# A change to a kernel

A Trainium2 kernel in raw Bass. Each change is traced through the code before it is run; then its result is given, and at the end why.

## The inputs

From the reference program:

~~~python
kernel_name = 'mk_adaln_ffn_d1_seqx_r2_c5e9a0'
~~~

The reference program's inputs, by name, type and shape:

~~~text
x: float32 [8, 512, 2048]
itok_B_6_15: int32 [8]
L0_cond_base_weight: float32 [2048, 2048]
L0_cond_base_bias: float32 [2048]
L0_cond_lora_A_w: float32 [32, 16, 2048]
L0_cond_lora_B_w: float32 [32, 2048, 16]
L0_ffn_Wq: float32 [64, 2048]
L0_ffn_Wr: float32 [48, 64]
L0_ffn_aux_keys: float32 [512, 64]
L0_ffn_aux_values: float32 [512, 2048]
L0_ffn_Wvd: float32 [128, 2048]
L0_ffn_Wvu: float32 [2048, 128]
L0_ffn_Wu1: float32 [512, 2048]
L0_ffn_bu1: float32 [512]
L0_ffn_Wu2: float32 [1, 512]
L0_ffn_bu2: float32 [1]
L0_ffn_gate_w1: float32 []
L0_ffn_gate_bias: float32 []
L0_ffn_log_rel: float32 [512]
~~~

## The kernel

This version passes the check below. Parts that the changes do not touch are left out, as marked.

~~~python
import concourse.bass as bass
from concourse import mybir
from contextlib import ExitStack
P = 128
D = 2048
KT = D // P
NB = 8
S = 512
TT = S // P
RANK = 16
REP = 3
KL = REP * 2 * RANK
BOT = 64
RDIM = 48
SLOTS = 512
VB = 128
FU = D // 4
FT = FU // P
NTOK = NB * S
WCOL = D + BOT
WHALF = D // 2
NXR = 8
NTILES = NB * KT
SENTINEL = -3.0e38
MASKED = -1.0e30
# ... lines 26 to 45 left out
):
    f32 = mybir.dt.float32
    f32r = mybir.dt.float32r
    ALU = mybir.AluOpType
    ACT = mybir.ActivationFunctionType
    AX = mybir.AxisListType
    h_dram = nc.dram_tensor("h_dram", (NB, KT, P, S), f32, kind="Internal").ap()
    r_dram = nc.dram_tensor("r_dram", (NB, KT, P, S), f32, kind="Internal").ap()
    ctx = ExitStack()
    with ctx:
        def sb(name, shape, dt=f32):
            return ctx.enter_context(nc.sbuf_tensor(name, shape, dt))
        def sem(name):
            return ctx.enter_context(nc.semaphore(name))
        def wait(eng, semaphore, value):
            if isinstance(value, int) and value <= 0:
                return
            eng.wait_ge(semaphore, value)
        xh = sb("xh", [P, KT, S], f32r)
        xl = sb("xl", [P, KT, S], f32r)
        xraw = sb("xraw", [P, NXR, S])
        wraw = sb("wraw", [P, 2, WHALF + BOT])
        wsp = sb("wsp", [P, 2, 2 * WCOL], f32r)
        ids_sb = sb("ids_sb", [1, NB], mybir.dt.int32)
        a_raw = sb("a_raw", [P, KT, RANK])
        a_sp = sb("a_sp", [P, KT, REP, 2, RANK], f32r)
        b_raw = sb("b_raw", [KL, S])
        b_sp = sb("b_sp", [KL, TT, S], f32r)
        ax_sp = sb("ax_sp", [KL, S], f32r)
        stage = sb("stage", [P, 4, S])
        h_sp = sb("h_sp", [P, 2, 2, S], f32r)
        sq = sb("sq", [P, S])
        sum_h = sb("sum_h", [P, S])
        sum_hh = sb("sum_hh", [P, S])
        qa = sb("qa", [P, S], f32r)
        qb = sb("qb", [P, S], f32r)
        rep = sb("rep", [P, S])
        att = sb("att", [P, S])
        wt_sp = sb("wt_sp", [P, 2, TT, P], f32r)
        g_a = sb("g_a", [P, SLOTS], f32r)
        g_b = sb("g_b", [P, SLOTS], f32r)
        k_a = sb("k_a", [P, SLOTS], f32r)
        k_b = sb("k_b", [P, SLOTS], f32r)
        v_sp = sb("v_sp", [P, 2, TT, VB], f32r)
        z_all = sb("z_all", [P, NB, S])
        ident = sb("ident", [P, P])
        ones = sb("ones", [P, P])
        bias_sb = sb("bias_sb", [P, KT])
        bu1_sb = sb("bu1_sb", [P, FT])
        wu2_sb = sb("wu2_sb", [P, FT])
# ... lines 96 to 118 left out
        diag = sum_hh
        zg = sq
        z_sp = wsp[:, 1, 0:2 * S].rearrange("p (a s) -> p a s", a=2)
        wvu_hi = wsp[:, 0, 0:D]
        wvu_lo = wsp[:, 0, WCOL + BOT:WCOL + BOT + D]
        r_last = [xraw[:, 4 + o, :] for o in range(4)] + [xraw[:, o, :] for o in range(4)] \
            + [z_all[:, b, :] for b in range(NB - 1)] + [rep[:]]
        h_in = xraw[:, 0:4, :]
        r_in = xraw[:, 4:8, :]
        wvd_sb = z_all[:, 4:8, :].rearrange("p b (k v) -> p (b k) v", v=VB)
        values_in = z_all[:, 0:4, :]
        keys_sb = stage[0:BOT, 0, :]
        rk_sb = stage[0:RDIM, 1, :]
        wr_sb = stage[0:RDIM, 2, 0:BOT]
        wrt_sb = stage[0:BOT, 3, 0:RDIM]
        bank = [ctx.enter_context(nc.psum_tensor(f"bank{i}", [P, 512], f32)) for i in range(8)]
        main_ps = bank[0:2]
        q_ps, lora_ps, sc_ps, at_ps, wt_ps, z_ps = bank[2:8]
        stat_ps = z_ps[:, P:P + 2 * TT]
        aux_last = [bank[4], bank[5], bank[0], bank[1]]
        u_ps = [bank[0], bank[1], bank[3], bank[2]]
        aux_ps = bank[4:6]
        gate_ps = bank[6]
        learned_ps = bank[7][:, 0:TT]
        mean_ps = bank[7][:, 8:9]
        ids_in = sem("ids_in")
        keys_in = sem("keys_in")
        small_in = sem("small_in")
        wvd_in = sem("wvd_in")
        values_ready = [sem(f"values_ready{i}") for i in range(4)]
# ... lines 149 to 154 left out
        setup_act = sem("setup_act")
        setup_dve = sem("setup_dve")
        vslice_used = sem("vslice_used")
        xh_ready = sem("xh_ready")
# ... lines 159 to 163 left out
        al_ready = sem("al_ready")
        bh_ready = sem("bh_ready")
        bl_ready = sem("bl_ready")
        lora_done = sem("lora_done")
        axh_ready = sem("axh_ready")
        ax_ready = sem("ax_ready")
        main_done = sem("main_done")
        h_ready = sem("h_ready")
        sq_ready = sem("sq_ready")
# ... lines 173 to 192 left out
        wt_done = sem("wt_done")
        wth_ready = sem("wth_ready")
        wtl_ready = sem("wtl_ready")
        z_done = sem("z_done")
        z_ready = sem("z_ready")
        mstep = sem("mstep")
        ln_ready = sem("ln_ready")
# ... lines 200 to 214 left out
        SUB = ALU.subtract
        TOPK_STEPS = 5
        GATE_STEPS = 9
        LATE_SLICE = 12
        WVU_STEPS = (6, 9)
        QUERY_STEP = [4, 4, 5, 5]
        AUX_AT = {k: [] for k in range(KT)}
        for i in range(KT):
            AUX_AT[6 + i // 2 if i < 14 else i - 1].append(i)
        STEP_OF = {o: k for k, os in AUX_AT.items() for o in os}
        block = ctx.enter_context(nc.Block())
        @block.sync
        def _(sp):
            sp.dma_start(ids_sb[:], ids).then_inc(ids_in, 16)
            def load_x(b, k):
                sp.dma_start(xraw[:, k % NXR, :], x[b, k]).then_inc(raw_in[k % NXR], 16)
            def load_w(tile, half):
                n0, n1 = (0, WHALF) if half == 0 else (WHALF, WCOL)
                sp.dma_start(wraw[:, half, 0:n1 - n0], w[tile, :, n0:n1]).then_inc(w_in[half], 16)
            def adapter(b):
                return sp.value_load(ids_sb[0:1, bass.ds(b, 1)], min_val=0, max_val=lora_a.shape[0] - 1)
            def load_b(b, c):
                which = adapter(b)
                wait(sp, bl_ready, b * TT + c)
                for r in range(2 * REP):
                    sp.dma_start(b_raw[r * RANK:(r + 1) * RANK, :], lora_b[which, c]).then_inc(b_in, 16)
            for k in range(NXR // 2):
                load_x(0, k)
# ... lines 243 to 253 left out
            load_b(0, 0)
            sp.dma_start(keys_sb, keys_t).then_inc(keys_in, 16)
            sp.dma_start(wr_sb, wr).then_inc(keys_in, 16)
            sp.dma_start(wrt_sb, wr_t).then_inc(keys_in, 16)
            sp.dma_start(rep[BOT:BOT + 1, :], log_rel).then_inc(keys_in, 16)
            sp.dma_start(rep[96:97, :], log_rel).then_inc(keys_in, 16)
            sp.dma_start(bias_sb[:], base_bias).then_inc(small_in, 16)
            sp.dma_start(bu1_sb[:], bu1).then_inc(small_in, 16)
            sp.dma_start(wu2_sb[:], wu2).then_inc(small_in, 16)
            for dst, src in ((bu2_sb, bu2), (gw_sb, gate_w1), (gb_sb, gate_bias)):
                sp.dma_start(dst[:], src.broadcast_to([P, 1])).then_inc(small_in, 16)
            def row(b, last, values=False):
                for o in range(KT):
                    n = b * KT + o
                    if values:
                        if o == 0:
                            sp.dma_start(wvd_sb, wvd_t).then_inc(wvd_in, 16)
                        wait(sp, vslice_used, o - 4 + 1)
                        sp.dma_start(values_in[:, o % 4, :], values_t[o]).then_inc(values_ready[o % 4], 16)
                    tile = (o + 1) % KT if not (last and o == KT - 1) else KT
                    for half in range(2):
                        wait(sp, wl_ready, 2 * n + half + 1)
                        load_w(tile, half)
                    if o == 1 and not last:
                        which = adapter(b + 1)
                        wait(sp, al_ready, b + 1)
                        sp.dma_start(a_raw[:], lora_a[which]).then_inc(a_in, 16)
                    if o % TT == 1 and not (last and o > KT - TT):
                        load_b(b + (o // TT + 1) // TT, (o // TT + 1) % TT)
                    if o == 2:
                        for k in range(NXR):
                            wait(sp, xl_ready, b * KT + k + NXR + 1)
                            load_x(b + 1, k)
                for k in range(NXR, KT):
                    wait(sp, xl_ready, (b + 1) * KT + k - NXR + 1)
                    load_x(b + 1, k)
# ... lines 290 to 312 left out
            def row2(c, h_row, r_row):
                for k in range(KT):
                    if h_row:
                        if isinstance(c, int) and c == 0 and k < 4:
                            sp.wait_ge(xl_ready, NB * KT + 8 + k + 1)
                        else:
                            wait(sp, hl_ready, NTILES + c * KT + k - 4 + 1)
                        sp.dma_start(h_in[:, k % 4, :], h_dram[c, k]).then_inc(raw_in[k % 4], 16)
                    if r_row:
                        for o in range(KT):
                            if (k == 4 if o < 4 else k == min(KT - 1, STEP_OF[o - 4] + 3)):
                                load_r(c - 1, o)
# ... lines 325 to 337 left out
        def _(pool):
            filled = ((ones[:], 1.0), (ident[:], 0.0), (qb[BOT:P, :].bitcast(f32), 1.0),
                      (g_b[BOT:P, :].bitcast(f32), 0.0), (k_b[BOT:P, :].bitcast(f32), 0.0))
            for i, (tile, value) in enumerate(filled):
                wait(pool, consts, i)
                pool.memset(tile, value).then_inc(consts, 1)
            pool.wait_ge(consts, 5)
            pool.affine_select(out=ident[:], in_=ident[:], compare_op=ALU.not_equal, fill=1.0, base=0,
                               pattern=[[-1, P]], channel_multiplier=1).then_inc(consts, 1)
        @block.scalar
        def _(act):
            def to_hi(dst, src):
                return act.activation(dst, src, ACT.Copy)
            def split_x_hi(b, k):
                wait(act, raw_in[k % NXR], 16 * (2 * b + k // NXR + 1))
                wait(act, x_used, (b - 1) * KT + k + 1)
                wait(act, r_ready, (b - 1) * KT + k + 1)
                to_hi(xh[:, k, :], xraw[:, k % NXR, :]).then_inc(xh_ready, 1)
            def split_w_hi(m, slot, halves):
                for half in halves:
                    n = WHALF + half * BOT
                    wait(act, w_in[half], 16 * (m + 1))
                    if half == 0:
                        wait(act, h_used, m - 1)
                    to_hi(wsp[:, slot, half * WHALF:half * WHALF + n], wraw[:, half, 0:n])\
                        .then_inc(wh_ready, 1)
            def split_a_hi(b):
                wait(act, a_in, 16 * (b + 1))
                wait(act, lora_done, b)
                for r in range(REP):
                    last = to_hi(a_sp[:, :, r, 0, :], a_raw[:])
                last.then_inc(ah_ready, 1)
            def exp_tile(i):
                wait(act, topk, TOPK_STEPS * (i + 1))
                act.activation(att[:], att[:], ACT.Exp, bias=nmax[:], accum_out=esum[:])\
                    .then_inc(exp_ready, 1)
            def wt_hi(i):
                wait(act, wt_done, i + 1)
                wait(act, z_done, i)
                to_hi(wt_sp[:, 0, :, :], wt_ps[:].rearrange("p (s t) -> p s t", s=TT))\
                    .then_inc(wth_ready, 1)
            def z_copy(b, t):
                wait(act, z_done, b * TT + t + 1)
                act.activation(z_all[:, b, t * P:(t + 1) * P], z_ps[:, 0:P], ACT.Copy)\
                    .then_inc(z_ready, 1)
            def query_hi(b):
                wait(act, h_used, (b + 1) * KT)
                wait(act, wgt_ready, b * TT)
                wait(act, wt_done, b * TT)
                act.activation(att[0:BOT, :], q_ps[BOT:P, :], ACT.Copy).then_inc(qt_ready, 1)
                wait(act, qf_ready, b + 1)
                wait(act, scores_done, b * TT)
                act.activation(qa[0:BOT, :], rep[0:BOT, :], ACT.Copy).then_inc(qh_ready, 1)
                act.activation(qb[0:BOT, :], rep[0:BOT, :], ACT.Copy).then_inc(qh_ready, 1)
            def router_key_product():
                act.wait_ge(setup_pe, 1)
                act.activation(rk_sb, main_ps[1][0:RDIM, :], ACT.Copy).then_inc(setup_act, 1)
            def factors_hi():
                act.wait_ge(keys_in, 80)
                act.wait_ge(setup_pe, 2)
                act.activation(att[0:BOT, :], q_ps[0:BOT, :], ACT.Copy, scale=float(RDIM) ** -0.5)
                act.activation(sq[0:BOT, :], keys_sb, ACT.Copy, scale=float(BOT) ** -0.5)\
                    .then_inc(setup_act, 1)
                act.wait_ge(setup_act, 2)
                act.wait_ge(consts, 6)
                for dst_a, dst_b, src in ((g_a, g_b, att), (k_a, k_b, sq)):
                    to_hi(dst_a[0:BOT, :], src[0:BOT, :])
                    to_hi(dst_a[BOT:P, :], src[0:BOT, :])
                    to_hi(dst_b[BOT:BOT + 1, :], rep[BOT:BOT + 1, :])
                    to_hi(dst_b[96:97, :], rep[96:97, :]).then_inc(setup_act, 1)
                act.wait_ge(small_in, 96)
                act.activation(gb_half[:], gb_sb[:], ACT.Copy, scale=0.5)
                act.activation(gw_half[:], gw_sb[:], ACT.Copy, scale=0.5)
                act.activation(bu2_half[:], bu2_sb[:], ACT.Copy, scale=0.5)
            def values_hi():
                act.wait_ge(vslice_used, KT)
                for s in range(TT):
                    last = to_hi(v_sp[:, 0, s, :], bank[4 + s][:, 0:VB])
                last.then_inc(setup_act, 1)
            act.wait_ge(consts, 1)
            act.activation(nmax[:], ones[:, 0:1], ACT.Copy)
            for k in range(KT):
                split_x_hi(0, k)
# ... lines 421 to 424 left out
            def store_h(b, o):
                act.dma_start(h_dram[b, o], stage[:, o % 2, :]).then_inc(h_out[o % 2], 16)
            def store_r(b, o):
                wait(act, r_ready, b * KT + o + 1)
                act.dma_start(r_dram[b, o], stage[:, 2 + o % 2, :]).then_inc(r_out[o % 2], 16)
            def row(b, first, last):
                wait(act, lora_done, b + 1)
                wait(act, main_done, b * KT)
                to_hi(ax_sp[:], lora_ps[0:KL, :]).then_inc(axh_ready, 1)
                for o in range(KT):
                    n = b * KT + o
                    t = o // TT
                    if not first and o % TT == 3:
                        wt_hi((b - 1) * TT + t)
                    if o == KT - 1:
                        for k in range(LATE_SLICE if last else KT - 1):
                            split_x_hi(b + 1, k)
                    if o % TT == 0:
                        wait(act, b_in, 2 * REP * 16 * (b * TT + t + 1))
                        wait(act, main_done, b * KT)
                        to_hi(b_sp[:, t, :], b_raw[:]).then_inc(bh_ready, 1)
                    if o < KT - 1:
                        split_w_hi(n + 1, (o + 1) % 2, (0, 1))
                    if o == 0 and not first:
                        query_hi(b - 1)
                    if not first and o % TT == 1:
                        exp_tile((b - 1) * TT + t)
                    if o == 2 and not last:
                        split_a_hi(b + 1)
                    if first and o == 0:
                        factors_hi()
                    slot = o % 2
                    wait(act, main_done, n + 1)
                    wait(act, hl_ready, n - 1)
                    wait(act, h_out[slot], 16 * (b * (KT // 2) + o // 2))
                    act.activation(stage[:, slot, :], main_ps[slot][:], ACT.Identity,
                                   bias=bias_sb[:, o:o + 1]).then_inc(h_ready, 1)
                    wait(act, h_used, n - 1)
                    wait(act, h_ready, n + 1)
                    to_hi(h_sp[:, slot, 0, :], stage[:, slot, :]).then_inc(hh_ready, 1)
                    if o == KT - 1 and not last:
                        split_w_hi(n + 1, 0, (0,))
                        split_x_hi(b + 1, KT - 1)
                        split_w_hi(n + 1, 0, (1,))
                    wait(act, s2_ready, n)
                    if first and o == 0:
                        act.wait_ge(setup_dve, 2)
                    act.activation(sq[:], stage[:, slot, :], ACT.Square).then_inc(sq_ready, 1)
                    store_h(b, o)
                    if o > 0:
                        store_r(b, o - 1)
                    if not first and o % TT == 3:
                        z_copy(b - 1, t)
                store_r(b, KT - 1)
            row(0, True, False)
            values_hi()
            row(1, False, False)
            with act.Fori(2, NB - 1) as b:
                row(b, False, False)
            row(NB - 1, False, True)
            def h_hi(c, k):
                m = c * KT + k
                wait(act, raw_in[k % 4], 16 * (2 * (NB + 1) + c * (KT // 4) + k // 4 + 1))
                wait(act, h_used, NTILES + m - 1)
                to_hi(h_sp[:, k % 2, 0, :], h_in[:, k % 4, :]).then_inc(hh_ready, 1)
            def gelus(c):
                wait(act, acc_step, c * FT)
# ... lines 492 to 498 left out
            def store_out(c, o):
                wait(act, out_ready, c * KT + o + 1)
                act.dma_start(out[c, o], stage[:, o % 4, :]).then_inc(out_in[o % 4], 16)
            def gate_act(c, k):
                if k == 2:
                    wait(act, learned_done, c + 1)
                    wait(act, gate_step, GATE_STEPS * c)
                    act.activation(sg[:], learned_ps, ACT.Tanh, bias=bu2_half[:], scale=0.5)\
                        .then_inc(tanh_ready, 1)
                if k == 3:
                    wait(act, gate_step, GATE_STEPS * c + 5)
                    act.activation(gt[:], un[:], ACT.Tanh, bias=gb_half[:], scale=gw_half[:])\
                        .then_inc(tanh_ready, 1)
                if k == 5:
                    wait(act, zg_ready, c + 1)
                    wait(act, aux_done, c * KT)
                    to_hi(z_sp[:, 0, :], zg[:]).then_inc(zgh_ready, 1)
            def row2(c, u_row, aux_row, first=False):
                for k in range(KT):
                    if u_row:
                        h_hi(c, k)
                    if first:
                        if k == 0:
                            query_hi(NB - 1)
                        if k < KT - LATE_SLICE:
                            split_x_hi(NB, LATE_SLICE + k)
                        if k in WVU_STEPS:
                            split_w_hi(NTILES, 0, (WVU_STEPS.index(k),))
                        if k % 3 == 1 and k > 1:
                            wt_hi((NB - 1) * TT + k // 3 - 1)
                        if k % 3 == 2 and k > 2:
                            z_copy(NB - 1, k // 3 - 1)
                        if k % 3 == 2 and k < 12:
                            exp_tile((NB - 1) * TT + k // 3)
                        if k == 14:
                            wait(act, mstep, 4)
                            act.activation(norm_t[:], var_t[:], ACT.Ln, bias=1.0).then_inc(ln_ready, 1)
                    if aux_row:
                        if k == 0:
                            gelus(c - 1)
                        gate_act(c - 1, k)
                        for o in AUX_AT[k]:
                            if o > 0:
                                store_out(c - 1, o - 1)
                if aux_row:
                    store_out(c - 1, KT - 1)
# ... lines 545 to 550 left out
        def _(dve):
            def lo(dst, src, hi):
                return dve.tensor_tensor(dst, src, hi.bitcast(f32), SUB)
            def split_x_lo(b, k):
                wait(dve, xh_ready, b * KT + k + 1)
                lo(xl[:, k, :], xraw[:, k % NXR, :], xh[:, k, :]).then_inc(xl_ready, 1)
            def split_w_lo(m, slot, halves=(0, 1)):
                if 0 in halves:
                    wait(dve, wh_ready, 2 * m + 1)
                    lo(wsp[:, slot, WCOL + BOT:WCOL + BOT + WHALF], wraw[:, 0, 0:WHALF],
                       wsp[:, slot, 0:WHALF]).then_inc(wl_ready, 1)
                if 1 in halves:
                    wait(dve, wh_ready, 2 * m + 2)
                    lo(wsp[:, slot, WCOL:WCOL + BOT], wraw[:, 1, WHALF:WHALF + BOT], wsp[:, slot, D:WCOL])
                    lo(wsp[:, slot, WCOL + BOT + WHALF:2 * WCOL], wraw[:, 1, 0:WHALF],
                       wsp[:, slot, WHALF:D]).then_inc(wl_ready, 1)
            def split_a_lo(b):
                wait(dve, ah_ready, b + 1)
                for r in range(REP):
                    last = lo(a_sp[:, :, r, 1, :], a_raw[:], a_sp[:, :, r, 0, :])
                last.then_inc(al_ready, 1)
            def carry():
                dve.memset(carrier[:], 0.0)
            def top_eight(i):
                selected(i)
                masked(i)
            def selected(i):
                wait(dve, scores_done, i + 1)
                carry()
                dve.max(top8[:], sc_ps[:]).then_inc(topk, 1)
                wait(dve, topk, TOPK_STEPS * i + 1)
                carry()
                dve.match_replace(rep[:], top8[:], sc_ps[:], SENTINEL).then_inc(topk, 1)
            def masked(i):
                wait(dve, topk, TOPK_STEPS * i + 2)
                dve.tensor_scalar(rep[:], rep[:], SENTINEL, MASKED, ALU.not_equal, ALU.mult)\
                    .then_inc(topk, 1)
                wait(dve, topk, TOPK_STEPS * i + 3)
                wait(dve, wt_done, i)
                dve.tensor_tensor(att[:], at_ps[:], rep[:], ALU.add).then_inc(topk, 1)
                wait(dve, topk, TOPK_STEPS * i + 4)
                dve.tensor_reduce(nmax[:], att[:], AX.X, ALU.max, negate=True).then_inc(topk, 1)
            def normalise(i):
                wait(dve, exp_ready, i + 1)
                dve.reciprocal(rsum[:], esum[:]).then_inc(rsum_ready, 1)
                wait(dve, rsum_ready, i + 1)
                dve.tensor_scalar(att[:], att[:], rsum[:], None, ALU.mult).then_inc(wgt_ready, 1)
            def wt_lo(i):
                wait(dve, wth_ready, i + 1)
                lo(wt_sp[:, 1, :, :], wt_ps[:].rearrange("p (s t) -> p s t", s=TT), wt_sp[:, 0, :, :])\
                    .then_inc(wtl_ready, 1)
            def query_lo(b):
                wait(dve, qt_ready, b + 1)
                dve.tensor_tensor(rep[0:BOT, :], q_ps[0:BOT, :], att[0:BOT, :], ALU.add)\
                    .then_inc(qf_ready, 1)
                wait(dve, qh_ready, 2 * b + 1)
                wait(dve, qf_ready, b + 1)
                lo(qa[BOT:P, :], rep[0:BOT, :], qa[0:BOT, :]).then_inc(qab_ready, 1)
            def copy_stats(b):
                wait(dve, stats_done, b + 1)
                dve.tensor_copy(stats[:, b, :, :], stat_ps.rearrange("p (a t) -> p a t", a=2))\
                    .then_inc(stats_ready, 1)
            def factors_lo():
                dve.wait_ge(setup_act, 3)
                lo(g_b[0:BOT, :], att[0:BOT, :], g_a[0:BOT, :])
                lo(g_b[96:97, :], rep[96:97, :], g_b[96:97, :]).then_inc(setup_dve, 1)
                dve.wait_ge(setup_act, 4)
                lo(k_b[0:BOT, :], sq[0:BOT, :], k_a[0:BOT, :])
                lo(k_b[96:97, :], rep[96:97, :], k_b[96:97, :]).then_inc(setup_dve, 1)
            def values_lo():
                dve.wait_ge(setup_act, 5)
                for s in range(TT):
                    last = lo(v_sp[:, 1, s, :], bank[4 + s][:, 0:VB], v_sp[:, 0, s, :])
                last.then_inc(setup_dve, 1)
            for k in range(KT):
                split_x_lo(0, k)
                if k == 2:
                    split_a_lo(0)
            split_w_lo(0, 0)
            def row(b, first, last):
                wait(dve, axh_ready, b + 1)
                lo(ax_sp[2 * RANK:4 * RANK, :], lora_ps[2 * RANK:4 * RANK, :],
                   ax_sp[2 * RANK:4 * RANK, :]).then_inc(ax_ready, 1)
                for o in range(KT):
                    n = b * KT + o
                    t = o // TT
                    slot = o % 2
                    if not first and o % TT == 1:
                        top_eight((b - 1) * TT + t)
                    if not first and o % TT == 3:
                        wt_lo((b - 1) * TT + t)
                    if o == KT - 1:
                        for k in range(LATE_SLICE if last else KT - 1):
                            split_x_lo(b + 1, k)
                    if o % TT == 0:
                        wait(dve, bh_ready, b * TT + t + 1)
                        lo(b_sp[4 * RANK:KL, t, :], b_raw[4 * RANK:KL, :], b_sp[4 * RANK:KL, t, :])\
                            .then_inc(bl_ready, 1)
                    if o < KT - 1:
                        split_w_lo(n + 1, (o + 1) % 2)
                    if o == 0 and not first:
                        copy_stats(b - 1)
                        query_lo(b - 1)
                    if not first and o % TT == 1:
                        normalise((b - 1) * TT + t)
                    if o == 2 and not last:
                        split_a_lo(b + 1)
                    if first and o == 0:
                        factors_lo()
                    h_tile = stage[:, slot, :]
                    r_tile = stage[:, 2 + slot, :]
                    wait(dve, h_ready, n + 1)
                    wait(dve, r_out[slot], 16 * (b * (KT // 2) + o // 2))
                    dve.tensor_tensor(r_tile, h_tile, xl[:, o, :].bitcast(f32), ALU.add)\
                        .then_inc(rx_ready, 1)
                    wait(dve, rx_ready, n + 1)
                    dve.tensor_tensor(r_tile, r_tile, xh[:, o, :].bitcast(f32), ALU.add)\
                        .then_inc(r_ready, 1)
                    if o == KT - 1 and not last:
                        split_w_lo(n + 1, 0, (0,))
                        split_x_lo(b + 1, KT - 1)
                    if o == 0:
                        wait(dve, stats_done, b)
                        dve.tensor_copy(sum_h[:], h_tile).then_inc(s1_ready, 1)
                    else:
                        wait(dve, s1_ready, n)
                        dve.tensor_tensor(sum_h[:], sum_h[:], h_tile, ALU.add).then_inc(s1_ready, 1)
                    wait(dve, hh_ready, n + 1)
                    lo(h_sp[:, slot, 1, :], h_tile, h_sp[:, slot, 0, :]).then_inc(hl_ready, 1)
                    if o == KT - 1 and not last:
                        split_w_lo(n + 1, 0, (1,))
                    wait(dve, sq_ready, n + 1)
                    if o == 0:
                        dve.tensor_copy(sum_hh[:], sq[:]).then_inc(s2_ready, 1)
                    else:
                        wait(dve, s2_ready, n)
                        dve.tensor_tensor(sum_hh[:], sum_hh[:], sq[:], ALU.add).then_inc(s2_ready, 1)
            row(0, True, False)
            values_lo()
# ... lines 690 to 713 left out
            def gate_dve(c, k):
# ... lines 715 to 751 left out
                if k == 4:
                    wait(dve, gate_done, c + 1)
                    wait(dve, zgl_ready, c)
                    dve.tensor_tensor(zg[:], gate_ps[:], z_all[:, c, :], ALU.mult).then_inc(zg_ready, 1)
                if k == 5:
                    wait(dve, zgh_ready, c + 1)
                    lo(z_sp[:, 1, :], zg[:], z_sp[:, 0, :]).then_inc(zgl_ready, 1)
            def add_out_last(o):
                c = NB - 1
# ... lines 761 to 775 left out
            def row2(c, u_row, aux_row, first=False):
                for k in range(KT):
                    if u_row:
                        m = NTILES + c * KT + k
                        wait(dve, hh_ready, m + 1)
                        lo(h_sp[:, k % 2, 1, :], h_in[:, k % 4, :], h_sp[:, k % 2, 0, :])\
                            .then_inc(hl_ready, 1)
                    if first:
                        if k == 0:
                            copy_stats(NB - 1)
                            query_lo(NB - 1)
                        if k < KT - LATE_SLICE:
                            split_x_lo(NB, LATE_SLICE + k)
                        if k == 3:
                            variances()
                        if k in WVU_STEPS:
                            split_w_lo(NTILES, 0, (WVU_STEPS.index(k),))
                        if k % 3 == 1 and k > 1:
                            wt_lo((NB - 1) * TT + k // 3 - 1)
                        if k % 3 == 1 and k < 12:
                            selected((NB - 1) * TT + k // 3)
                        if k % 3 == 2 and k < 12:
                            masked((NB - 1) * TT + k // 3)
                        if k % 3 == 0 and k > 0 and k < 13:
                            normalise((NB - 1) * TT + k // 3 - 1)
                        if k == 15:
                            mean_of_logs()
                            for i in range(2):
                                dve.wait_ge(h_out[i], 16 * NTILES // 2)
                                dve.wait_ge(r_out[i], 16 * NTILES // 2)
                    if aux_row:
                        gate_dve(c - 1, k)
                        for o in AUX_AT[k]:
                            if u_row:
                                add_out(c - 1, o)
                            else:
                                add_out_last(o)
# ... lines 813 to 818 left out
        def _(pe):
            def router_keys():
                pe.wait_ge(keys_in, 80)
                pe.matmul(main_ps[1][0:RDIM, :], wrt_sb, keys_sb, start=True, stop=True)\
                    .then_inc(setup_pe, 1)
            def router_factor():
                pe.wait_ge(setup_act, 1)
                pe.matmul(q_ps[0:BOT, :], wr_sb, rk_sb, start=True, stop=True).then_inc(setup_pe, 1)
            def values_pass(k):
                if k == 0:
                    pe.wait_ge(wvd_in, 16)
                pe.wait_ge(values_ready[k % 4], 16 * (k // 4 + 1))
                for s in range(TT):
                    last = pe.matmul(bank[4 + s][:, 0:VB], values_in[:, k % 4, s * P:(s + 1) * P],
                                     wvd_sb[:, k, :], start=(k == 0), stop=(k == KT - 1))
                last.then_inc(vslice_used, 1)
            def lora_a_pass(b):
                wait(pe, al_ready, b + 1)
                wait(pe, ax_ready, b)
                for k in range(KT):
                    wait(pe, xl_ready, b * KT + k + 1)
                    a_k = a_sp[:, k, :, :, :].rearrange("p r a n -> p (r a n)")
                    pe.matmul(lora_ps[0:KL, :], a_k, xh[:, k, :], start=(k == 0), stop=False)
                    last = pe.matmul(lora_ps[0:KL, :], a_k, xl[:, k, :], start=False, stop=(k == KT - 1))
                last.then_inc(lora_done, 1)
            def query_pass(n, o):
                slot = o % 2
                wait(pe, hl_ready, n + 1)
                wq = wsp[:, slot, D:D + 2 * BOT]
                pe.matmul(q_ps[:], wq, h_sp[:, slot, 0, :], start=(o == 0), stop=False)
                pe.matmul(q_ps[:], wq, h_sp[:, slot, 1, :], start=False, stop=(o == KT - 1)).then_inc(h_used, 1)
            def stats_pass(b):
                wait(pe, s2_ready, (b + 1) * KT)
                wait(pe, z_ready, b * TT)
                for i, s in enumerate((sum_h, sum_hh)):
                    for t in range(TT):
                        last = pe.matmul(stat_ps[:, i * TT + t:i * TT + t + 1], s[:, t * P:(t + 1) * P],
                                         ones[:, 0:1], start=True, stop=True)
                last.then_inc(stats_done, 1)
            def scores(b, t):
                i = b * TT + t
                if t == 0:
                    wait(pe, qab_ready, b + 1)
                    wait(pe, qh_ready, 2 * b + 2)
                wait(pe, topk, TOPK_STEPS * i)
                tok = slice(t * P, (t + 1) * P)
                pe.matmul(sc_ps[:], qa[:, tok], g_a[:], start=True, stop=False)
                pe.matmul(sc_ps[:], qb[:, tok], g_b[:], start=False, stop=True)
                pe.matmul(at_ps[:], qa[:, tok], k_a[:], start=True, stop=False)
                pe.matmul(at_ps[:], qb[:, tok], k_b[:], start=False, stop=True).then_inc(scores_done, 1)
            def transposes(i):
                wait(pe, wgt_ready, i + 1)
                wait(pe, wtl_ready, i)
                for s in range(TT):
                    last = pe.transpose(wt_ps[:, s * P:(s + 1) * P], att[:, s * P:(s + 1) * P], ident[:])
                last.then_inc(wt_done, 1)
            def z_pass(b, t):
                i = b * TT + t
                wait(pe, wtl_ready, i + 1)
                wait(pe, z_ready, i)
                if t == 0:
                    wait(pe, stats_ready, b + 1)
                parts = [(0, 0), (0, 1), (1, 0)]
                for s in range(TT):
                    for j, (v, m) in enumerate(parts):
                        last = pe.matmul(z_ps[:, 0:P], v_sp[:, v, s, :], wt_sp[:, m, s, :],
                                         start=(s == 0 and j == 0), stop=(s == TT - 1 and j == 2))
                last.then_inc(z_done, 1)
            lora_a_pass(0)
            router_keys()
            def row(b, first, last):
                for o in range(KT):
                    n = b * KT + o
                    t = o // TT
                    slot = o % 2
                    acc_ps = main_ps[slot][:]
                    if not first and o % TT == 1:
                        scores(b - 1, t)
                    if not first and o % TT == 3:
                        transposes((b - 1) * TT + t)
                    wait(pe, h_ready, n - 1)
                    for k in range(KT):
                        if k % (KT // 2) == 0:
                            wait(pe, wl_ready, 2 * n + k // (KT // 2) + 1)
                        w_hi = wsp[:, slot, k * P:(k + 1) * P]
                        w_lo = wsp[:, slot, WCOL + BOT + k * P:WCOL + BOT + (k + 1) * P]
                        pe.matmul(acc_ps, w_hi, xh[:, k, :], start=(k == 0), stop=False)
                        pe.matmul(acc_ps, w_hi, xl[:, k, :], start=False, stop=False)
                        last_k = pe.matmul(acc_ps, w_lo, xh[:, k, :], start=False, stop=False)
                        if o == KT - 1:
                            last_k.then_inc(x_used, 1)
                        if first and o == 0 and k == 8:
                            router_factor()
                        if k == QUERY_STEP[o % TT] and not (first and o == 0):
                            if o == 1:
                                wait(pe, qf_ready, b)
                                if first:
                                    pe.wait_ge(setup_act, 2)
                            query_pass(n - 1, (o - 1) % KT)
                            if o == 0:
                                stats_pass(b - 1)
                    if o == 0:
                        wait(pe, ax_ready, b + 1)
                    if o % TT == 0:
                        wait(pe, bl_ready, b * TT + t + 1)
                    pe.matmul(acc_ps, b_sp[:, t, (o % TT) * P:(o % TT + 1) * P], ax_sp[:],
                              start=False, stop=True).then_inc(main_done, 1)
                    if first:
                        values_pass(o)
                    if not first and o % TT == 3:
                        z_pass(b - 1, t)
                if not last:
                    lora_a_pass(b + 1)
                if first:
                    pe.wait_ge(setup_dve, 3)
            row(0, True, False)
            row(1, False, False)
            with pe.Fori(2, NB - 1) as b:
                row(b, False, False)
            row(NB - 1, False, True)
            def u1_pass(c, k):
                m0 = NTILES + c * KT + k
                slot = k % 2
                wait(pe, hl_ready, m0 + 1)
                if isinstance(c, int) and c == 0:
                    pe.wait_ge(xl_ready, NB * KT + k + 1)
                for m in range(FT):
                    if k == 0:
                        if isinstance(c, int) and c == 0:
                            if m == 0:
                                pe.wait_ge(h_ready, NTILES)
                            if m == 3:
                                pe.wait_ge(qf_ready, NB)
                        else:
                            wait(pe, gelu_ready, (c - 1) * FT + m + 1)
                    f = slice(m * P, (m + 1) * P)
                    pe.matmul(u_ps[m][:], xh[:, k, f], h_sp[:, slot, 0, :], start=(k == 0), stop=False)
                    pe.matmul(u_ps[m][:], xh[:, k, f], h_sp[:, slot, 1, :], start=False, stop=False)
                    last = pe.matmul(u_ps[m][:], xl[:, k, f], h_sp[:, slot, 0, :], start=False,
                                     stop=(k == KT - 1))
                    if k == KT - 1 and m < FT - 1:
                        last.then_inc(u_done, 1)
                last.then_inc(h_used, 1)
# ... lines 962 to 968 left out
            def gate_pass(c):
                wait(pe, gate_step, GATE_STEPS * (c + 1))
                wait(pe, zg_ready, c)
                pe.matmul(gate_ps[:], ones[:], diag[:], start=True, stop=True).then_inc(gate_done, 1)
            def aux_pass(c, o, banks):
                if o == 0:
                    wait(pe, zgl_ready, c + 1)
                if banks is aux_ps or o < 2:
                    wait(pe, out_ready, c * KT + o - 1)
                elif o >= 4:
                    wait(pe, out_ready, c * KT + o - 3)
                ps = banks[o % len(banks)][:]
                f = slice(o * P, (o + 1) * P)
                pe.matmul(ps, wvu_hi[:, f], z_sp[:, 0, :], start=True, stop=False)
                pe.matmul(ps, wvu_hi[:, f], z_sp[:, 1, :], start=False, stop=False)
                pe.matmul(ps, wvu_lo[:, f], z_sp[:, 0, :], start=False, stop=True).then_inc(aux_done, 1)
            def row2(c, u_row, aux_row, first=False):
                for k in range(KT):
                    if first and k == 0:
                        query_pass(NTILES - 1, KT - 1)
                        stats_pass(NB - 1)
                    if first and k % 3 == 1 and k > 1:
                        transposes((NB - 1) * TT + k // 3 - 1)
                    if first and k % 3 == 1 and k < 12:
                        scores(NB - 1, k // 3)
                    if aux_row:
                        if k == 2:
                            learned_pass(c - 1)
                        if k == 4:
                            gate_pass(c - 1)
                        for o in AUX_AT[k]:
                            aux_pass(c - 1, o, aux_ps if u_row else aux_last)
                    if u_row:
                        u1_pass(c, k)
                    if first and k % 3 == 1 and k > 1:
                        z_pass(NB - 1, k // 3 - 1)
                    if first and k == KT - 1:
                        pe.wait_ge(z_ready, NB * TT)
                        pe.wait_ge(mstep, 5)
                        pe.matmul(mean_ps, ones[:], rowsum[:], start=True, stop=True).then_inc(mean_done, 1)
            row2(0, True, False, first=True)
            row2(1, True, True)
            with pe.Fori(2, NB) as c:
                row2(c, True, True)
            row2(NB, False, True)
def kernel(**inputs):
    import numpy as np
    import concourse.bacc as bacc
    from concourse.bass_utils import run_bass_kernel_spmd
    def arr(name):
        return np.asarray(inputs[name])
# ... lines 1020 to 1029 left out
    given = {
# ... lines 1031 to 1033 left out
        "base_bias": arr("L0_cond_base_bias").reshape(KT, P).T,
        "lora_a": lora_a.reshape(na, RANK, KT, P).transpose(0, 3, 2, 1),
        "lora_b": arr("L0_cond_lora_B_w").reshape(na, TT, S, RANK).transpose(0, 1, 3, 2),
        "wr": arr("L0_ffn_Wr"),
        "wr_t": arr("L0_ffn_Wr").T,
# ... lines 1039 to 1050 left out
    for name, a in given.items():
        a = np.ascontiguousarray(a)
        arrays[f"in_{name}"] = a
        args.append(nc.dram_tensor(f"in_{name}", a.shape, mybir.dt.from_np(a.dtype), kind="ExternalInput").ap())
    out_t = nc.dram_tensor("out_0", (NB, KT, P, S), mybir.dt.float32, kind="ExternalOutput").ap()
# ... lines 1056 to 1060 left out
~~~

## The check

Each version is built for the chip and then run in the instruction-level simulator with its race detector on. The run must end, and the outputs must be finite and agree with the reference within bounds. A version can fail by a data race, a semaphore race, a deadlock, NaN or inf, wrong values, a read of memory that it has not written, or a refusal by the build. The simulator fills memory that was never written with NaN and refuses most reads of bytes that still belong to an earlier tile.

## Change 1, to the kernel above

~~~diff
--- before.py
+++ after.py
@@ -70,7 +70,7 @@
         a_raw = sb("a_raw", [P, KT, RANK])
         a_sp = sb("a_sp", [P, KT, REP, 2, RANK], f32r)
         b_raw = sb("b_raw", [KL, S])
-        b_sp = sb("b_sp", [KL, TT, S], f32r)
+        b_sp = sb("b_sp", [KL, 2, S], f32r)
         ax_sp = sb("ax_sp", [KL, S], f32r)
         stage = sb("stage", [P, 4, S])
         h_sp = sb("h_sp", [P, 2, 2, S], f32r)
@@ -81,7 +81,7 @@
         qb = sb("qb", [P, S], f32r)
         rep = sb("rep", [P, S])
         att = sb("att", [P, S])
-        wt_sp = sb("wt_sp", [P, 2, TT, P], f32r)
+        wt_sp = sb("wt_sp", [P, 2, TT, 2, P], f32r)
         g_a = sb("g_a", [P, SLOTS], f32r)
         g_b = sb("g_b", [P, SLOTS], f32r)
         k_a = sb("k_a", [P, SLOTS], f32r)
@@ -134,7 +134,7 @@
         bank = [ctx.enter_context(nc.psum_tensor(f"bank{i}", [P, 512], f32)) for i in range(8)]
         main_ps = bank[0:2]
         q_ps, lora_ps, sc_ps, at_ps, wt_ps, z_ps = bank[2:8]
-        stat_ps = z_ps[:, P:P + 2 * TT]
+        stat_ps = z_ps[:, 2 * P:2 * P + 2 * TT]
         aux_last = [bank[4], bank[5], bank[0], bank[1]]
         u_ps = [bank[0], bank[1], bank[3], bank[2]]
         aux_ps = bank[4:6]
@@ -371,14 +371,16 @@
                 wait(act, topk, TOPK_STEPS * (i + 1))
                 act.activation(att[:], att[:], ACT.Exp, bias=nmax[:], accum_out=esum[:])\
                     .then_inc(exp_ready, 1)
-            def wt_hi(i):
+            def wt_hi(b, t):
+                i = b * TT + t
                 wait(act, wt_done, i + 1)
-                wait(act, z_done, i)
-                to_hi(wt_sp[:, 0, :, :], wt_ps[:].rearrange("p (s t) -> p s t", s=TT))\
+                if t % 2 == 0:
+                    wait(act, z_done, b * (TT // 2) + t // 2)
+                to_hi(wt_sp[:, 0, :, t % 2, :], wt_ps[:].rearrange("p (s t) -> p s t", s=TT))\
                     .then_inc(wth_ready, 1)
             def z_copy(b, t):
-                wait(act, z_done, b * TT + t + 1)
-                act.activation(z_all[:, b, t * P:(t + 1) * P], z_ps[:, 0:P], ACT.Copy)\
+                wait(act, z_done, b * (TT // 2) + t // 2 + 1)
+                act.activation(z_all[:, b, (t - 1) * P:(t + 1) * P], z_ps[:, 0:2 * P], ACT.Copy)\
                     .then_inc(z_ready, 1)
             def query_hi(b):
                 wait(act, h_used, (b + 1) * KT)
@@ -392,15 +394,16 @@
             def router_key_product():
                 act.wait_ge(setup_pe, 1)
                 act.activation(rk_sb, main_ps[1][0:RDIM, :], ACT.Copy).then_inc(setup_act, 1)
-            def factors_hi():
+            def factors():
                 act.wait_ge(keys_in, 80)
                 act.wait_ge(setup_pe, 2)
                 act.activation(att[0:BOT, :], q_ps[0:BOT, :], ACT.Copy, scale=float(RDIM) ** -0.5)
-                act.activation(sq[0:BOT, :], keys_sb, ACT.Copy, scale=float(BOT) ** -0.5)\
+                act.activation(rep[0:BOT, :], keys_sb, ACT.Copy, scale=float(BOT) ** -0.5)\
                     .then_inc(setup_act, 1)
+            def factors_hi():
                 act.wait_ge(setup_act, 2)
                 act.wait_ge(consts, 6)
-                for dst_a, dst_b, src in ((g_a, g_b, att), (k_a, k_b, sq)):
+                for dst_a, dst_b, src in ((g_a, g_b, att), (k_a, k_b, rep)):
                     to_hi(dst_a[0:BOT, :], src[0:BOT, :])
                     to_hi(dst_a[BOT:P, :], src[0:BOT, :])
                     to_hi(dst_b[BOT:BOT + 1, :], rep[BOT:BOT + 1, :])
@@ -435,14 +438,14 @@
                     n = b * KT + o
                     t = o // TT
                     if not first and o % TT == 3:
-                        wt_hi((b - 1) * TT + t)
+                        wt_hi(b - 1, t)
                     if o == KT - 1:
                         for k in range(LATE_SLICE if last else KT - 1):
                             split_x_hi(b + 1, k)
                     if o % TT == 0:
                         wait(act, b_in, 2 * REP * 16 * (b * TT + t + 1))
-                        wait(act, main_done, b * KT)
-                        to_hi(b_sp[:, t, :], b_raw[:]).then_inc(bh_ready, 1)
+                        wait(act, main_done, n - TT)
+                        to_hi(b_sp[:, t % 2, :], b_raw[:]).then_inc(bh_ready, 1)
                     if o < KT - 1:
                         split_w_hi(n + 1, (o + 1) % 2, (0, 1))
                     if o == 0 and not first:
@@ -452,6 +455,8 @@
                     if o == 2 and not last:
                         split_a_hi(b + 1)
                     if first and o == 0:
+                        factors()
+                    if first and o == 2:
                         factors_hi()
                     slot = o % 2
                     wait(act, main_done, n + 1)
@@ -467,13 +472,11 @@
                         split_x_hi(b + 1, KT - 1)
                         split_w_hi(n + 1, 0, (1,))
                     wait(act, s2_ready, n)
-                    if first and o == 0:
-                        act.wait_ge(setup_dve, 2)
                     act.activation(sq[:], stage[:, slot, :], ACT.Square).then_inc(sq_ready, 1)
                     store_h(b, o)
                     if o > 0:
                         store_r(b, o - 1)
-                    if not first and o % TT == 3:
+                    if not first and o % TT == 3 and t % 2 == 1:
                         z_copy(b - 1, t)
                 store_r(b, KT - 1)
             row(0, True, False)
@@ -525,8 +528,8 @@
                         if k in WVU_STEPS:
                             split_w_hi(NTILES, 0, (WVU_STEPS.index(k),))
                         if k % 3 == 1 and k > 1:
-                            wt_hi((NB - 1) * TT + k // 3 - 1)
-                        if k % 3 == 2 and k > 2:
+                            wt_hi(NB - 1, k // 3 - 1)
+                        if k in (8, 14):
                             z_copy(NB - 1, k // 3 - 1)
                         if k % 3 == 2 and k < 12:
                             exp_tile((NB - 1) * TT + k // 3)
@@ -595,9 +598,10 @@
                 dve.reciprocal(rsum[:], esum[:]).then_inc(rsum_ready, 1)
                 wait(dve, rsum_ready, i + 1)
                 dve.tensor_scalar(att[:], att[:], rsum[:], None, ALU.mult).then_inc(wgt_ready, 1)
-            def wt_lo(i):
-                wait(dve, wth_ready, i + 1)
-                lo(wt_sp[:, 1, :, :], wt_ps[:].rearrange("p (s t) -> p s t", s=TT), wt_sp[:, 0, :, :])\
+            def wt_lo(b, t):
+                wait(dve, wth_ready, b * TT + t + 1)
+                lo(wt_sp[:, 1, :, t % 2, :], wt_ps[:].rearrange("p (s t) -> p s t", s=TT),
+                   wt_sp[:, 0, :, t % 2, :])\
                     .then_inc(wtl_ready, 1)
             def query_lo(b):
                 wait(dve, qt_ready, b + 1)
@@ -615,7 +619,7 @@
                 lo(g_b[0:BOT, :], att[0:BOT, :], g_a[0:BOT, :])
                 lo(g_b[96:97, :], rep[96:97, :], g_b[96:97, :]).then_inc(setup_dve, 1)
                 dve.wait_ge(setup_act, 4)
-                lo(k_b[0:BOT, :], sq[0:BOT, :], k_a[0:BOT, :])
+                lo(k_b[0:BOT, :], rep[0:BOT, :], k_a[0:BOT, :])
                 lo(k_b[96:97, :], rep[96:97, :], k_b[96:97, :]).then_inc(setup_dve, 1)
             def values_lo():
                 dve.wait_ge(setup_act, 5)
@@ -638,13 +642,13 @@
                     if not first and o % TT == 1:
                         top_eight((b - 1) * TT + t)
                     if not first and o % TT == 3:
-                        wt_lo((b - 1) * TT + t)
+                        wt_lo(b - 1, t)
                     if o == KT - 1:
                         for k in range(LATE_SLICE if last else KT - 1):
                             split_x_lo(b + 1, k)
                     if o % TT == 0:
                         wait(dve, bh_ready, b * TT + t + 1)
-                        lo(b_sp[4 * RANK:KL, t, :], b_raw[4 * RANK:KL, :], b_sp[4 * RANK:KL, t, :])\
+                        lo(b_sp[4 * RANK:KL, t % 2, :], b_raw[4 * RANK:KL, :], b_sp[4 * RANK:KL, t % 2, :])\
                             .then_inc(bl_ready, 1)
                     if o < KT - 1:
                         split_w_lo(n + 1, (o + 1) % 2)
@@ -655,7 +659,7 @@
                         normalise((b - 1) * TT + t)
                     if o == 2 and not last:
                         split_a_lo(b + 1)
-                    if first and o == 0:
+                    if first and o == 2:
                         factors_lo()
                     h_tile = stage[:, slot, :]
                     r_tile = stage[:, 2 + slot, :]
@@ -791,7 +795,7 @@
                         if k in WVU_STEPS:
                             split_w_lo(NTILES, 0, (WVU_STEPS.index(k),))
                         if k % 3 == 1 and k > 1:
-                            wt_lo((NB - 1) * TT + k // 3 - 1)
+                            wt_lo(NB - 1, k // 3 - 1)
                         if k % 3 == 1 and k < 12:
                             selected((NB - 1) * TT + k // 3)
                         if k % 3 == 2 and k < 12:
@@ -849,7 +853,7 @@
                 pe.matmul(q_ps[:], wq, h_sp[:, slot, 1, :], start=False, stop=(o == KT - 1)).then_inc(h_used, 1)
             def stats_pass(b):
                 wait(pe, s2_ready, (b + 1) * KT)
-                wait(pe, z_ready, b * TT)
+                wait(pe, z_ready, b * (TT // 2))
                 for i, s in enumerate((sum_h, sum_hh)):
                     for t in range(TT):
                         last = pe.matmul(stat_ps[:, i * TT + t:i * TT + t + 1], s[:, t * P:(t + 1) * P],
@@ -873,15 +877,14 @@
                     last = pe.transpose(wt_ps[:, s * P:(s + 1) * P], att[:, s * P:(s + 1) * P], ident[:])
                 last.then_inc(wt_done, 1)
             def z_pass(b, t):
-                i = b * TT + t
-                wait(pe, wtl_ready, i + 1)
-                wait(pe, z_ready, i)
-                if t == 0:
+                wait(pe, wtl_ready, b * TT + t + 1)
+                wait(pe, z_ready, b * (TT // 2) + t // 2)
+                if t == 1:
                     wait(pe, stats_ready, b + 1)
                 parts = [(0, 0), (0, 1), (1, 0)]
                 for s in range(TT):
                     for j, (v, m) in enumerate(parts):
-                        last = pe.matmul(z_ps[:, 0:P], v_sp[:, v, s, :], wt_sp[:, m, s, :],
+                        last = pe.matmul(z_ps[:, 0:2 * P], v_sp[:, v, s, :], wt_sp[:, m, s, :, :],
                                          start=(s == 0 and j == 0), stop=(s == TT - 1 and j == 2))
                 last.then_inc(z_done, 1)
             lora_a_pass(0)
@@ -921,11 +924,11 @@
                         wait(pe, ax_ready, b + 1)
                     if o % TT == 0:
                         wait(pe, bl_ready, b * TT + t + 1)
-                    pe.matmul(acc_ps, b_sp[:, t, (o % TT) * P:(o % TT + 1) * P], ax_sp[:],
+                    pe.matmul(acc_ps, b_sp[:, t % 2, (o % TT) * P:(o % TT + 1) * P], ax_sp[:],
                               start=False, stop=True).then_inc(main_done, 1)
                     if first:
                         values_pass(o)
-                    if not first and o % TT == 3:
+                    if not first and o % TT == 3 and t % 2 == 1:
                         z_pass(b - 1, t)
                 if not last:
                     lora_a_pass(b + 1)
@@ -1000,10 +1003,10 @@
                             aux_pass(c - 1, o, aux_ps if u_row else aux_last)
                     if u_row:
                         u1_pass(c, k)
-                    if first and k % 3 == 1 and k > 1:
+                    if first and k in (7, 13):
                         z_pass(NB - 1, k // 3 - 1)
                     if first and k == KT - 1:
-                        pe.wait_ge(z_ready, NB * TT)
+                        pe.wait_ge(z_ready, NB * TT // 2)
                         pe.wait_ge(mstep, 5)
                         pe.matmul(mean_ps, ones[:], rowsum[:], start=True, stop=True).then_inc(mean_done, 1)
             row2(0, True, False, first=True)
~~~

### Trace

1. The hunks in order.
- `b_sp` becomes `[KL, 2, S]`.
- `wt_sp` becomes `[P, 2, TT, 2, P]`.
- `stat_ps` moves to columns 256:264 of bank 7.
- `wt_hi(b, t)` writes pair slot `t % 2`, with a `z_done` wait only for even t. `z_copy` moves 256 columns.
- `factors_hi` is split into `factors` (o == 0) and `factors_hi` (o == 2). The keys go to `rep[0:BOT]` instead of `sq`.
- ACT's `b_sp` guard becomes `main_done, n - TT`, with slot `t % 2`.
- ACT's wait on `setup_dve` 2 is removed.
- `z_copy` runs for odd t only, and in row2 at k 8 and 14.
- DVE: `wt_lo(b, t)`, `factors_lo` at o == 2 reading `rep`, and `b_sp` slot `t % 2`.
- PE: `stats_pass` waits `b * (TT // 2)`. `z_pass` runs for odd t over 256 columns. `b_sp` slot `t % 2`. `z_pass` in row2 at k 7 and 13. The mean waits `z_ready` 16.

2. Space. `b_sp` goes from 4*512*4 = 8192 bytes per partition to 4096. `wt_sp` goes from 2*4*128*4 = 4096 to 8192. The net change is zero.

3. Can a `b_sp` slot be overwritten early? At o = 4t ACT waits `main_done >= n - 4`, so tiles up to n-5 have finished. Slot `t % 2` was last read by slice t-2, tiles n-8 to n-5, and n-5 is covered.
- First trips: b=0, o=0 gives -4 and o=4 gives 0, both skipped, and both slots are fresh. o=8 waits for 4, and slot 0 was read by tiles 0 to 3.
- Across rows: b=1, o=0 gives n=16 and waits for 12. Slot 0 was read by t=2, tiles 8 to 11. o=4 waits for 16, and slot 1 was read by tiles 12 to 15.

DVE's in-place part follows `bh_ready`, and PE waits `bl_ready, b*TT+t+1` at o % TT == 0. All three use the same index.

4. Does that guard hang? ACT at tile n needs only tiles older than n-4. It has already passed `main_done, n` at the preceding tile, so the wait is met on arrival.

5. `wt_sp` reuse. `z_pass` for the pair reads both slots.
- t=0: `wt_hi` waits `z_done >= 2b`, every pair of earlier batches.
- t=1: no wait. Slot 1 was last read by that same earlier pair, and ACT passed the t=0 wait before it.
- t=2: `z_done >= 2b+1`, raised by `z_pass(b, 1)`.
- t=3: covered by t=2's wait.

DVE's low part waits `wth_ready, b*TT+t+1`. Both slots are filled before the read, since `z_pass(b, 1)` waits `wtl_ready >= 4b+2`.

6. `wt_ps` is still single. `transposes(i)` waits `wtl_ready, i`. DVE's read of the previous tile therefore ended, and ACT's read ended before it through `wth_ready`. PE no longer runs `z_pass` after t=0, but this wait is in `transposes` itself.

7. The `z_done` and `z_ready` counts. Each batch adds 2.
- Batch 0 in row 1: at o=7 `z_pass(0,1)` waits `z_ready >= 0` and `stats_ready >= 1`. `z_copy(0,1)` waits `z_done >= 1` and copies columns 0:256 to `z_all[:, 0, 0:256]`.
- At o=15 `z_pass(0,3)` waits `z_ready >= 1`, and `z_copy(0,3)` waits for 2 and writes 256:512.
- Middle batch 3: `z_done` and `z_ready` run from 6 to 8.
- Batch 7 in row2: k=7 gives t = 7//3-1 = 1, k=13 gives t=3. The copies are at k=8 (t=1) and k=14 (t=3). `wt_hi(7,2)` at k=10 waits for 15, which the k=7 pass raises. The mean waits `NB * TT // 2` = 16, the final total.

No printed wait keeps the old scale. Left-out bodies are not judged.

8. Order within o=7: PE's `transposes`, then the tile's matmuls, then `z_pass`. ACT's `wt_hi` and DVE's `wt_lo` come at the start of their o=7 work and need only `wt_done`, so there is no cycle. ACT's `z_copy` is at the end of o=7, after its `main_done` wait.

9. Bank 7. Z uses bytes 0:1024, and stats use 1024:1056. `stats_pass(b)` waits `z_ready >= 2b`, so batch b-1 has been copied before PE writes the bank. DVE's `copy_stats` reads before `stats_ready >= b+1`, which `z_pass` awaits at t == 1, now the first pass of the batch. The start flag clears bits over the whole bank and not its data, as the Trainium skill's PSUM page states. No stats group is open then. `mean_ps` at column 8 lies inside the z range, and is written only after `z_ready` 16.

10. Operands. The z output is 256 fp32 columns in one bank, within the 512 limit. The moving operand `wt_sp[:, m, s, :, :]` is [128, 2, 128], contiguous, 256 elements. The output `z_ps[:, 0:2 * P]` is flat. Does the differing rank matter? The element counts agree, and the column order is slot 0 then slot 1, that is tokens of t-1 then t, as `z_copy` stores them. The Trainium skill does not state a rank rule here, so a small doubt about the builder stays. The `wt_hi` and `wt_lo` operands are [128, 4, 128] on both sides.

11. `factors`, first row only. It writes `att[0:64]` and `rep[0:64]` after `keys_in` 80 and `setup_pe` 2, raising `setup_act` to 2. Does anything overwrite these before o == 2? DVE writes `rep` and `att` only in `selected`, `masked`, `normalise` and `query_lo`, all guarded by `not first` in row 0. `rep` rows 64 and 96 come from DMA and are disjoint. `sq` is now free for Square at o == 0, so the removed `setup_dve` wait guarded bytes no longer read by `factors_lo`.

12. Later overwrites. ACT's `query_hi(0)` writes `att` after `h_used` 16. That increment comes in row 1, after PE's `setup_dve` 3, hence after `factors_lo` and `values_lo`. DVE's `query_lo(0)` writes `rep` after its own `factors_lo` reads, which had awaited `setup_act` 4, the end of ACT's reads. The `setup_act` order stays 1, 2, 3, 4, 5. PE's wait for 2 at tile 1 is met from `factors` at tile 0.

13. `keys_sb` is `stage[0:64, 0, :]`. Formerly `setup_act` 2 was awaited on ACT before the h activation wrote `stage` slot 0. Now ACT reads keys and, after `main_done` 1, writes that slot with no semaphore on the read. Is that a race? Both instructions are on ScalarE, whose queue is strict FIFO by the PSUM page. The later instruction writes only what its pipeline yields after the earlier one has taken its inputs. It is a write after a read, whereas the measured same-engine hazard is a read after a write. Some doubt about the detector remains. PE's use of the keys ended before `setup_pe` 2.

14. Does o == 2 deadlock? ACT does `split_a_hi(1)` first: `a_in` 32 from SP at o == 1, whose waits are `wl_ready` up to 4 and `al_ready` 1. DVE has both before its o == 2. Then `factors_hi` needs `setup_act` 2, which `factors` raised, and `consts` 6 and `small_in` 96, independent of the tiles' compute. DVE's `factors_lo` then gets 3 and 4. Up to its `main_done`, PE's tile 2 needs only the split weights, `h_ready` 1 and `hl_ready` 2, all already given.

15. Weighing. The reuse distances of `b_sp` and `wt_sp` are covered, counts end at 16, and the `stats_ready` wait moved with the first pass. The riskiest new access is `wt_hi` filling slot 1 with no wait of its own; `wait(act, z_done, b * (TT // 2) + t // 2)` at the even step closes it. Residual doubts are the `stage` slot 0 write after read on one engine and the operand rank. The forecast is that the version passes.

Verdict before the run: it passes the check (chance of passing: 82 in 100).

### Result

The version failed with a data race.

~~~text
RaceCondition: Single-core race (core 0)
WRITE(stage) without proper synchronization with prior op READ(stage) which is Activation instruction #29, but this WRITE is only synchronized with Activation instructions through #25.
Prior Instruction I-1611 : ACT Activation out=[dt.float32@rep_set:[[512, 64], [1, 512]]] in=[dt.float32@stage_set:[[2048, 64], [1, 512]], 0, 0.125, 0] func=ActivationFunctionType.Copy  update:S[setup_act]++1
Current Instruction I-1613 : ACT Activation wait:S[main_done]>=1 out=[dt.float32@stage_set:[[2048, 128], [1, 512]]] in=[dt.float32@bank0_set:[[512, 128], [1, 512]], dt.float32@bias_sb_set:[[16, 128], [1, 1]], 1, 0] func=ActivationFunctionType.Identity  update:S[h_ready]++1
~~~

## Trying a fix

Step 13 names this pair but wrongly lets ScalarE queue order settle it. I-1611 is the last copy in `factors`: it reads `keys_sb`, which is `stage[0:BOT, 0, :]`, and raises `setup_act` to 2. I-1613 is tile 0's Identity activation; its `main_done` wait says nothing of that read, so ACT is synchronised only through #25, not #29. Before the change, `factors_hi` waited for `setup_act` 2 at o == 0; the split moved that wait to o == 2. With `keys_sb` left on `stage` slot 0, a repair must have ACT await the copy's completion before writing that slot. The end of `factors` is the place: that wait also precedes every read in `factors_hi`.

~~~diff
--- before.py
+++ after.py
@@ -401,6 +401,6 @@
                 act.activation(rep[0:BOT, :], keys_sb, ACT.Copy, scale=float(BOT) ** -0.5)\
                     .then_inc(setup_act, 1)
+                act.wait_ge(setup_act, 2)
             def factors_hi():
-                act.wait_ge(setup_act, 2)
                 act.wait_ge(consts, 6)
                 for dst_a, dst_b, src in ((g_a, g_b, att), (k_a, k_b, rep)):
~~~

ACT's own second increment satisfies the wait, so it needs no other engine and cannot deadlock. It covers #29 before I-1613 and still orders the `att` and `rep` copies before `factors_hi` reads them. No count or space changes. The main risk is a later fault that the early stop hid, in the paired z passes, the two `b_sp` slots or a left-out line; the printed waits there hold when recounted, so passing is likely. Chance of passing: 88 in 100.

The patched version passed the check.

The run confirms that the moved wait closes the reported race and that no further fault trips the check; the patched version was not run on a chip. The patch cures the fault. It makes the h activation wait for the keys copy, an order the original kernel also imposed, and keeps the rest of the change. The paired z passes and the two `b_sp` slots were run only together.

## Why change 1 failed

The deciding rule is the message's: to pass this race detector, an ACT write over bytes that an earlier ACT instruction read needs a wait or an explicit drain that shows the read complete, and queue order does not count. Whether a chip would be harmed is unclear: the Trainium skill's page "PSUM — Partial Sum Buffer" calls ScalarE's queue strict FIFO, and the same-engine hazard measured on its page "VectorE: DVE Perf Modes" is a read after a write.

The trace in hindsight. Step 13 found the exact pair and then dismissed it, resting on the strict FIFO queue and on the claim that the later instruction writes only "after the earlier one has taken its inputs". Order of issue was thus used as completion.

The printed code pointed the other way. ACT waits on its own counters between dependent instructions, such as `wait(act, h_ready, n + 1)` before `to_hi`, there for a read after a write. Asking what the moved `act.wait_ge(setup_act, 2)` had ordered, and whether `main_done` 1 implies `setup_act` 2, would have shown the race: `router_factor` in tile 0 waits for 1 only.

Step 14 checked the delayed `factors_hi` for deadlock only. Step 15 carried the doubt but ranked another access as the riskiest. The recounts of `b_sp`, `z_done` and `z_ready` in steps 3, 5 and 7 hold, and the patched version keeps those changes.

To carry over. When a wait moves later on its own engine, list every buffer that the instructions it waited for read or write, aliases such as `keys_sb` on `stage` included. For each overwrite of such a buffer, each read of what they wrote and, in PSUM, each access by another engine to the same bank, that now comes before the wait, find another wait or an explicit drain that shows them complete; two TensorE matmuls on one row tile need none between them.
